# Tail and head rework of the raw-Bass conditional-residual kernel: DMA'd bias for the last five rows, split final store, finer first loads, reordered SBUF allocation

A Trainium2 kernel in raw Bass, reviewed for correctness before it was run.

## The reference

~~~python
import numpy as np
import jax
import jax.numpy as jnp
def _softmax(x, axis=-1):
    return jax.nn.softmax(x, axis=axis)
def _gelu(x):
    return jax.nn.gelu(x, approximate=True)
def _silu(x):
    return jax.nn.silu(x)
def _sigmoid(x):
    return jax.nn.sigmoid(x)
def _layernorm(x, axis=-1, eps=1e-05):
    m = jnp.mean(x, axis=axis, keepdims=True)
    v = jnp.var(x, axis=axis, keepdims=True)
    return (x - m) / jnp.sqrt(v + eps)
def _scatter_add(tgt, idx, src, axis=0):
    return tgt.at[idx].add(src)
def _segment_sum(src, seg, n):
    return jax.ops.segment_sum(src, seg, n)
kernel_name = 'mk_cond_resid_d2_seqx_r2_655991'
def setup_inputs(seed: int=0):
    np.random.seed(seed)
    _w = jnp.asarray
    def _rec_inputs():
        import jax
        import jax.numpy as jnp
        _rk = jax.random.key(seed)
        x = -0.0003929 + 0.9999 * jax.random.normal(jax.random.fold_in(_rk, 1), (64, 128, 512), jnp.float32)
        _lenS = 128 - jax.random.randint(jax.random.fold_in(_rk, 7), (64,), 0, max(1, 128 // 4) + 1, jnp.int32)
        _lenS2 = 128 - jax.random.randint(jax.random.fold_in(_rk, 8), (64,), 0, max(1, 128 // 4) + 1, jnp.int32)
        itok_B_0_2 = jax.random.randint(jax.random.fold_in(_rk, 11), (64,), 0, 3, jnp.int32)
        itok_B_0_63 = jax.random.randint(jax.random.fold_in(_rk, 12), (64,), 0, 64, jnp.int32)
        return (x, itok_B_0_2, itok_B_0_63)
    x, itok_B_0_2, itok_B_0_63 = _rec_inputs()
    def _L0_cond_setup():
        import jax, jax.numpy as jnp
        import numpy as np
        NEG_INF = -1e+30
        key = jax.random.key(seed)
        k1, k2, k3, k4, k5 = jax.random.split(key, 5)
        B, S, D, A = (16, 512, 512, 128)
        hidden = jax.random.normal(k1, (B, S, D), dtype=jnp.float32)
        W1 = jax.random.normal(k2, (D, A), dtype=jnp.float32) / np.sqrt(D)
        b1 = jax.random.normal(k3, (A,), dtype=jnp.float32) * 0.01
        v = jax.random.normal(k4, (A,), dtype=jnp.float32) / np.sqrt(A)
        prompt_type_ids = jax.random.randint(k5, (B,), 0, 3, dtype=jnp.int32)
        return {'hidden': hidden, 'W1': W1, 'b1': b1, 'v': v, 'prompt_type_ids': prompt_type_ids}
    _L0_cond_all = _L0_cond_setup()
    _L0_cond_in = {k: v for k, v in _L0_cond_all.items() if k in ('W1', 'b1', 'v')}
    del _L0_cond_all
    def _L1_cond_setup():
        import jax, jax.numpy as jnp
        import numpy as np
        NUM_CATEGORIES = 64
        INPUT_DIM = 512
        HIDDEN_DIM = 512
        B = 128
        S = 64
        key = jax.random.key(seed)
        kx, kc, kw = jax.random.split(key, 3)
        x = jax.random.normal(kx, (B, S, INPUT_DIM), dtype=jnp.float32)
        cat_ids = jax.random.randint(kc, (B,), 0, NUM_CATEGORIES, dtype=jnp.int32)
        W = 0.02 * jax.random.normal(kw, (NUM_CATEGORIES, INPUT_DIM, HIDDEN_DIM), dtype=jnp.float32)
        b = jnp.zeros((NUM_CATEGORIES, HIDDEN_DIM), dtype=jnp.float32)
        return {'x': x, 'cat_ids': cat_ids, 'W': W, 'b': b}
    _L1_cond_all = _L1_cond_setup()
    _L1_cond_in = {k: v for k, v in _L1_cond_all.items() if k in ('W', 'b')}
    del _L1_cond_all
    return {'x': x, 'itok_B_0_2': itok_B_0_2, 'itok_B_0_63': itok_B_0_63, 'L0_cond_W1': _L0_cond_in['W1'], 'L0_cond_b1': _L0_cond_in['b1'], 'L0_cond_v': _L0_cond_in['v'], 'L1_cond_W': _L1_cond_in['W'], 'L1_cond_b': _L1_cond_in['b']}
def reference(x, itok_B_0_2, itok_B_0_63, L0_cond_W1, L0_cond_b1, L0_cond_v, L1_cond_W, L1_cond_b):
    import jax
    import jax.numpy as jnp
    def _L0_cond_ref(hidden, W1, b1, v, prompt_type_ids):
        import jax, jax.numpy as jnp
        import numpy as np
        NEG_INF = -1e+30
        B, S, D = hidden.shape
        attn_in = jnp.tanh(jnp.einsum('bsd,da->bsa', hidden, W1) + b1)
        scores = jnp.einsum('bsa,a->bs', attn_in, v)
        idx = jnp.arange(S)
        j = idx[:, None]
        l = idx[None, :]
        prefix_m = l <= j
        postfix_m = l >= j
        cloze_m = l != j
        pt = prompt_type_ids[:, None, None]
        mask = jnp.where(pt == 0, prefix_m[None], jnp.where(pt == 1, postfix_m[None], cloze_m[None]))
        masked_scores = jnp.where(mask, scores[:, None, :], NEG_INF)
        p = jax.nn.softmax(masked_scores, axis=-1)
        cnt = jnp.sum(mask, axis=-1).astype(hidden.dtype)
        pooled = jnp.einsum('bjl,bld->bjd', p, hidden) / cnt[..., None]
        return pooled
    def _L1_cond_ref(x, cat_ids, W, b):
        import jax, jax.numpy as jnp
        import numpy as np
        NUM_CATEGORIES = 64
        INPUT_DIM = 512
        HIDDEN_DIM = 512
        B = 128
        S = 64
        selected_W = W[cat_ids]
        selected_b = b[cat_ids]
        out = jnp.einsum('bsd,bdh->bsh', x, selected_W) + selected_b[:, None, :]
        return out
    x = x + _L0_cond_ref(x, L0_cond_W1, L0_cond_b1, L0_cond_v, itok_B_0_2)
    x = x + _L1_cond_ref(x, itok_B_0_63, L1_cond_W, L1_cond_b)
    return x
_drawn_inputs = setup_inputs
def setup_inputs(seed=0):
    import zlib
    import numpy as np
    out = dict(_drawn_inputs(seed))
    spreads = {'L1_cond_b': (0.0, 0.1)}
    factors = {'L0_cond_W1': 4.115, 'L0_cond_b1': 8.0, 'L0_cond_v': 3.449}
    for name, (base, spread) in spreads.items():
        noise = np.random.default_rng([zlib.crc32(name.encode()), seed]).standard_normal(out[name].shape)
        drawn = base * np.exp(spread * noise) if base else spread * noise
        out[name] = jnp.asarray(drawn.astype(out[name].dtype))
    for name, factor in factors.items():
        out[name] = (out[name] * factor).astype(out[name].dtype)
    return out
~~~

## The kernel before

This version passed the check below.

~~~python
from contextlib import ExitStack
import concourse.bass as bass
from concourse import mybir
ALU = mybir.AluOpType
ACT = mybir.ActivationFunctionType
AXIS_X = mybir.AxisListType.X
F32 = mybir.dt.float32
F32R = mybir.dt.float32r
BF16 = mybir.dt.bfloat16
I32 = mybir.dt.int32
MASKED = -1e30
def program(nc, xg, ids, w1, w, bias, out):
    GROUPS, P, DC, GS = xg.shape
    A = w1.shape[1] // DC
    C = w.shape[0]
    D = w.shape[3]
    S = P
    G = GS // S
    B = GROUPS * G
    assert A == P and w1.shape[1] == DC * A + 2 and D == DC * P and C == P // 2
    HALF = DC // 2
    NX, NT, NW, NH, NL, NZ, NO, NY = 3, 2, 5, 4, 3, 3, 4, 5
    RAW = G
    ctx = ExitStack()
    with ctx:
        def sb(name, shape, dt):
            return ctx.enter_context(nc.sbuf_tensor(name, shape, dt))
        def bank(name):
            return ctx.enter_context(nc.psum_tensor(name, [P, 512], F32))
        def sem(name):
            return ctx.enter_context(nc.semaphore(name))
        w1_hi = sb("w1_hi", [P, DC, A], F32R)
        w1_lo = sb("w1_lo", [P, DC, A], F32R)
        b_both = sb("b_both", [P, D], F32R)
        mix_hi = [sb(f"mix_hi{i}", [P, G, S], F32R) for i in range(2)]
        mix_lo = [sb(f"mix_lo{i}", [P, G, S], F32R) for i in range(2)]
        probs = sb("probs", [P, G, S], F32)
        av_hi = sb("av_hi", [P, GS], F32R)
        av_lo = sb("av_lo", [P, GS], F32R)
        z_hi = [sb(f"z_hi{i}", [P, D], F32R) for i in range(NZ)]
        z_lo = [sb(f"z_lo{i}", [P, D], F32R) for i in range(NZ)]
        ident = sb("ident", [P, P], F32)
        ones = sb("ones", [P, P], F32R)
        warm = sb("warm", [P, 256], BF16)
        one_hot = sb("one_hot", [P, B], F32R)
        seen = sb("seen", [P, B], F32)
        xT_hi = [sb(f"xT_hi{i}", [P, DC, GS], F32R) for i in range(NT)]
        xT_lo = [sb(f"xT_lo{i}", [P, DC, GS], F32R) for i in range(NT)]
        w_hi = [sb(f"w_hi{i}", [P, DC, D], F32R) for i in range(NH)]
        w_lo = [sb(f"w_lo{i}", [P, DC, D], F32R) for i in range(NL)]
        w_raw = [sb(f"w_raw{i}", [P, DC, D], F32) for i in range(NW)]
        x_raw = [sb(f"x_raw{i}", [P, DC, GS], F32) for i in range(NX)]
        out_sb = [sb(f"out_sb{i}", [P, D], F32) for i in range(NO)]
        attn = sb("attn", [P, GS], F32)
        b_raw = sb("b_raw", [P, D], F32)
        is_prefix = sb("is_prefix", [P, B], F32)
        is_postfix = sb("is_postfix", [P, B], F32)
        cat_high = sb("cat_high", [P, B], F32)
        row_prefix = sb("row_prefix", [1, B], F32)
        row_postfix = sb("row_postfix", [1, B], F32)
        type_row = sb("type_row", [1, B], I32)
        ids_row = sb("ids_row", [1, 2 * B], I32)
        ids_all = sb("ids_all", [P, 2 * B], F32)
        cat_all = ids_all[:, 0:B]
        type_all = ids_all[:, B:2 * B]
        mask = [sb(f"mask{i}", [P, G, S], BF16) for i in range(2)]
        penalty = sb("penalty", [P, 3, S], BF16)
        ids_bf = sb("ids_bf", [1, 2 * B], BF16)
        ones_bf = sb("ones_bf", [1, P], BF16)
        w1_pack = sb("w1_pack", [P, DC * A + 2], F32)
        w1_raw = w1_pack[:, 0:DC * A].rearrange("p (c a) -> p c a", c=DC)
        b1_col = w1_pack[:, DC * A:DC * A + 1]
        v_col = w1_pack[:, DC * A + 1:DC * A + 2]
        neg_max = sb("neg_max", [P, G], F32)
        row_sum = sb("row_sum", [P, G], F32)
        row_div = sb("row_div", [P, G], F32)
        row_scale = sb("row_scale", [P, G], F32)
        row_i = sb("row_i", [P, 3], I32)
        row_f = sb("row_f", [P, 3], F32)
        table = sb("table", [P, 1], F32)
        ps_y = [bank(f"ps_y{i}") for i in range(NY)]
        ps_pre = bank("ps_pre")
        ps_scores = bank("ps_scores")
        ps_pT = bank("ps_pT")
        ids_in = sem("ids_in")
        w1_in = sem("w1_in")
        ids_bf_ready = sem("ids_bf_ready")
        ids_spread = sem("ids_spread")
        ids_ready = sem("ids_ready")
        b_low_in = sem("b_low_in")
        b_high_in = sem("b_high_in")
        x0_in = [sem(f"x0_in{h}") for h in range(2)]
        x_in = [sem(f"x_in{i}") for i in range(NX)]
        w_in = [sem(f"w_in{i}") for i in range(NW)]
        out_stored = [sem(f"out_stored{i}") for i in range(NO)]
        pool_step = sem("pool_step")
        consts_ready = sem("consts_ready")
        warm_ready = sem("warm_ready")
        ones_ready = sem("ones_ready")
        setup_step = sem("setup_step")
        kinds_step = sem("kinds_step")
        kinds_ready = sem("kinds_ready")
        row_f_ready = sem("row_f_ready")
        seen_ready = sem("seen_ready")
        w1_hi_ready = sem("w1_hi_ready")
        w1_lo_ready = sem("w1_lo_ready")
        b_hi_ready = sem("b_hi_ready")
        bias_ready = sem("bias_ready")
        wi_ready = sem("wi_ready")
        w_hi_ready = sem("w_hi_ready")
        w_lo_ready = sem("w_lo_ready")
        xT_hi_ready = sem("xT_hi_ready")
        xT_lo_ready = sem("xT_lo_ready")
        pre_done = sem("pre_done")
        attn_ready = sem("attn_ready")
        av_hi_ready = sem("av_hi_ready")
        av_lo_ready = sem("av_lo_ready")
        scores_done = sem("scores_done")
        mask_ready = sem("mask_ready")
        neg_max_ready = sem("neg_max_ready")
        exp_ready = sem("exp_ready")
        div_ready = sem("div_ready")
        scale_ready = sem("scale_ready")
        probs_ready = sem("probs_ready")
        probsT_done = sem("probsT_done")
        mix_hi_ready = sem("mix_hi_ready")
        mix_lo_ready = sem("mix_lo_ready")
        xw_done = sem("xw_done")
        z_hi_ready = sem("z_hi_ready")
        z_lo_ready = sem("z_lo_ready")
        pz_done = sem("pz_done")
        out_ready = sem("out_ready")
        block = ctx.enter_context(nc.Block())
        halves = [slice(h * HALF, (h + 1) * HALF) for h in range(2)]
        def w_count(k):
            return k - RAW + 1
        def wi_count(k):
            return {3: 6, 4: 5}.get(k, k + 2)
        @block.sync
        def _(sp):
            def load_w(k):
                cat = sp.value_load(ids_row[0:1, k:k + 1], min_val=0, max_val=C - 1)
                if k - NW >= RAW:
                    sp.wait_ge(w_lo_ready, w_count(k - NW))
                elif k >= NW:
                    sp.wait_ge(xw_done, k - NW + 1)
                sp.dma_start(w_raw[k % NW][:], w[bass.ds(cat, 1)].rearrange("a p c h -> p (a c) h"))\
                    .then_inc(w_in[k % NW], 16)
            def load_x(g):
                if g == NX:
                    sp.wait_ge(xw_done, RAW)
                elif g > NX:
                    sp.wait_ge(xT_lo_ready, g - NX)
                    sp.wait_ge(pre_done, g - NX + 1)
                sp.dma_start(x_raw[g % NX][:], xg[g]).then_inc(x_in[g % NX], 16)
            def store(k):
                sp.wait_ge(out_ready, k + 1)
                sp.dma_start(out[k], out_sb[k % NO][:]).then_inc(out_stored[k % NO], 16)
            sp.dma_start(ids_row[:], ids.rearrange("(a n) -> a n", a=1)).then_inc(ids_in, 16)
            for h, c in enumerate(halves):
                sp.dma_start(x_raw[0][:, c, :], xg[0][:, c, :]).then_inc(x0_in[h], 16)
            sp.wait_ge(ids_in, 16)
            sp.wait_ge(x0_in[1], 16)
            load_w(1)
            load_w(2)
            load_x(1)
            load_w(4)
            load_w(3)
            load_w(5)
            sp.dma_start(b_raw[0:C, :], bias).then_inc(b_low_in, 16)
            sp.dma_start(b_raw[C:P, :], bias).then_inc(b_high_in, 16)
            load_x(2)
            load_w(6)
            for t in range(B + 3):
                g, b = t // G, t % G
                if t >= 3:
                    store(t - 3)
                if b == 3 and g + 3 < GROUPS:
                    load_x(g + 3)
                if t + 2 + NW < B:
                    load_w(t + 2 + NW)
            for slot in range(NO):
                sp.wait_ge(out_stored[slot], 16 * (B // NO + (1 if slot < B % NO else 0)))
        @block.gpsimd
        def _(pool):
            def mask_group(g):
                if g >= 2:
                    pool.wait_ge(neg_max_ready, g - 1)
                for i in range(G):
                    kind = pool.value_load(type_row[0:1, G * g + i:G * g + i + 1], min_val=0, max_val=2)
                    last = nc.gpsimd.tensor_copy(mask[g % 2][:, i:i + 1, :], penalty[:, bass.ds(kind, 1), :])
                last.then_inc(mask_ready, 1)
            nc.gpsimd.memset(ident[:], 0.0).then_inc(pool_step, 1)
            nc.gpsimd.memset(penalty[:], 0.0).then_inc(pool_step, 1)
            pool.wait_ge(pool_step, 2)
            nc.gpsimd.affine_select(out=ident[:], in_=ident[:], compare_op=ALU.not_equal, fill=1.0, base=0,
                                    pattern=[[-1, P]], channel_multiplier=1).then_inc(consts_ready, 1)
            nc.gpsimd.affine_select(out=penalty[:, 0, :], in_=penalty[:, 0, :], compare_op=ALU.is_ge,
                                    fill=MASKED, base=0, pattern=[[-1, S]], channel_multiplier=1)\
                .then_inc(consts_ready, 1)
            nc.gpsimd.affine_select(out=penalty[:, 1, :], in_=penalty[:, 1, :], compare_op=ALU.is_ge,
                                    fill=MASKED, base=0, pattern=[[1, S]], channel_multiplier=-1)\
                .then_inc(consts_ready, 1)
            nc.gpsimd.affine_select(out=penalty[:, 2, :], in_=penalty[:, 2, :], compare_op=ALU.not_equal,
                                    fill=MASKED, base=0, pattern=[[-1, S]], channel_multiplier=1)\
                .then_inc(consts_ready, 1)
            nc.gpsimd.iota(row_i[:, 0:1], pattern=[[0, 1]], base=2 - S, channel_multiplier=1)\
                .then_inc(consts_ready, 1)
            nc.gpsimd.iota(row_i[:, 1:2], pattern=[[0, 1]], base=1, channel_multiplier=-1)\
                .then_inc(consts_ready, 1)
            nc.gpsimd.iota(row_i[:, 2:3], pattern=[[0, 1]], base=0, channel_multiplier=1)\
                .then_inc(consts_ready, 1)
            pool.wait_ge(consts_ready, 7)
            pool.wait_ge(kinds_ready, 1)
            mask_group(0)
            mask_group(1)
            pool.wait_ge(seen_ready, 1)
            for g in range(GROUPS):
                pool.wait_ge(exp_ready, g + 1)
                if g >= 1:
                    pool.wait_ge(scale_ready, g)
                nc.gpsimd.tensor_tensor(row_div[:], row_sum[:], seen[:, G * g:G * (g + 1)], ALU.mult)\
                    .then_inc(div_ready, 1)
                if g + 2 < GROUPS:
                    mask_group(g + 2)
        @block.scalar
        def _(act):
            def split_xT_hi(g):
                act.wait_ge(x_in[g % NX], 16 * (g // NX + (1 if g % NX else 0)))
                if g > NT:
                    act.wait_ge(xw_done, G * (g - NT + 1))
                nc.scalar.activation(xT_hi[g % NT][:], x_raw[g % NX][:], ACT.Copy).then_inc(xT_hi_ready, 1)
            def split_w_hi(k):
                act.wait_ge(wi_ready, wi_count(k))
                if k - NH >= RAW:
                    act.wait_ge(xw_done, k - NH + 1)
                nc.scalar.activation(w_hi[k % NH][:], w_raw[k % NW][:], ACT.Copy).then_inc(w_hi_ready, 1)
            def tanh_group(g):
                act.wait_ge(pre_done, g + 1)
                if g >= 1:
                    act.wait_ge(scores_done, g)
                nc.scalar.activation(attn[:], ps_pre[:], ACT.Tanh, bias=b1_col).then_inc(attn_ready, 1)
                act.wait_ge(attn_ready, g + 1)
                nc.scalar.activation(av_hi[:], attn[:], ACT.Copy, scale=v_col).then_inc(av_hi_ready, 1)
            def exp_group(g):
                act.wait_ge(neg_max_ready, g + 1)
                if g >= 1:
                    act.wait_ge(probsT_done, g)
                for i in range(G):
                    last = nc.scalar.activation(probs[:, i, :], ps_scores[:, i * S:(i + 1) * S], ACT.Exp,
                                                bias=neg_max[:, i:i + 1], scale=-1.0, accum_out=row_sum[:, i:i + 1])
                last.then_inc(exp_ready, 1)
            def scale_group(g):
                act.wait_ge(scale_ready, g + 1)
                for i in range(G):
                    last = nc.scalar.activation(probs[:, i, :], probs[:, i, :], ACT.Copy, scale=row_scale[:, i:i + 1])
                last.then_inc(probs_ready, 1)
            def split_mix_hi(g):
                act.wait_ge(probsT_done, g + 1)
                if g >= 2:
                    act.wait_ge(pz_done, G * (g - 1))
                nc.scalar.activation(mix_hi[g % 2][:], ps_pT[:].rearrange("p (b j) -> p b j", b=G), ACT.Copy)\
                    .then_inc(mix_hi_ready, 1)
            def split_z_hi(k):
                act.wait_ge(xw_done, k + 1)
                if k >= NZ:
                    act.wait_ge(pz_done, k - NZ + 1)
                nc.scalar.activation(z_hi[k % NZ][:], ps_y[k % NY][:], ACT.Copy).then_inc(z_hi_ready, 1)
            def copy_out(k):
                act.wait_ge(pz_done, k + 1)
                if k >= NO:
                    act.wait_ge(out_stored[k % NO], 16 * (k // NO))
                nc.scalar.activation(out_sb[k % NO][:], ps_y[k % NY][:], ACT.Copy).then_inc(out_ready, 1)
            act.dma_start(w1_pack[:], w1).then_inc(w1_in, 16)
            act.wait_ge(warm_ready, 1)
            nc.scalar.activation(table[:], warm[:, 0:1], ACT.Tanh)
            act.wait_ge(ids_in, 16)
            cat_0 = act.value_load(ids_row[0:1, 0:1], min_val=0, max_val=C - 1)
            act.dma_start(w_raw[0][:], w[bass.ds(cat_0, 1)].rearrange("a p c h -> p (a c) h")).then_inc(w_in[0], 16)
            act.wait_ge(w1_in, 16)
            nc.scalar.activation(w1_hi[:], w1_raw, ACT.Copy).then_inc(w1_hi_ready, 1)
            tanh_group(0)
            split_z_hi(0)
            exp_group(0)
            scale_group(0)
            split_xT_hi(1)
            split_z_hi(1)
            split_w_hi(4)
            split_z_hi(2)
            split_mix_hi(0)
            tanh_group(1)
            act.wait_ge(b_low_in, 16)
            act.wait_ge(b_high_in, 16)
            nc.scalar.activation(b_both[:], b_raw[:], ACT.Copy).then_inc(b_hi_ready, 1)
            split_w_hi(5)
            split_xT_hi(2)
            exp_group(1)
            split_z_hi(3)
            copy_out(0)
            scale_group(1)
            split_w_hi(6)
            split_mix_hi(1)
            split_z_hi(4)
            copy_out(1)
            copy_out(2)
            split_w_hi(7)
            split_z_hi(5)
            split_w_hi(8)
            tanh_group(2)
            copy_out(3)
            split_w_hi(9)
            for k in range(G + 3, B + 3):
                g, b = k // G, k % G
                if k <= B:
                    split_z_hi(k - 1)
                if b == 0 and g < GROUPS:
                    scale_group(g)
                if b == 1 and g < GROUPS:
                    split_mix_hi(g)
                if b == 2 and g + 1 < GROUPS:
                    tanh_group(g + 1)
                if b == 3 and k + 3 < B:
                    split_w_hi(k + 3)
                if b == 3 and g + 1 < GROUPS:
                    exp_group(g + 1)
                copy_out(k - 3)
                if b == 0 and g + 1 < GROUPS:
                    split_xT_hi(g + 1)
                if b != 3 and k + 3 < B:
                    split_w_hi(k + 3)
        @block.vector
        def _(dve):
            eye = ident[:].rearrange("p (a j) -> p a j", a=1)
            def diagonal(slot):
                return w_raw[slot][:].rearrange("p c (i j) -> p (c i) j", j=P)[:, ::DC + 1, :]
            def add_identity_0(h):
                dve.wait_ge(w_in[0], 16)
                blocks = diagonal(0)[:, halves[h], :]
                nc.vector.tensor_tensor(blocks, blocks, eye.to_broadcast([P, HALF, P]), ALU.add).then_inc(wi_ready, 1)
            def add_identity(k):
                dve.wait_ge(w_in[k % NW], 16 * (k // NW + 1))
                nc.vector.tensor_tensor(diagonal(k % NW), diagonal(k % NW), eye.to_broadcast([P, DC, P]), ALU.add)\
                    .then_inc(wi_ready, 1)
            def split_xT_lo(g):
                dve.wait_ge(xT_hi_ready, g)
                nc.vector.tensor_tensor(xT_lo[g % NT][:], x_raw[g % NX][:], xT_hi[g % NT][:].bitcast(F32),
                                        ALU.subtract).then_inc(xT_lo_ready, 1)
            def split_w_lo(k):
                dve.wait_ge(w_hi_ready, w_count(k))
                if k - NL >= RAW:
                    dve.wait_ge(xw_done, k - NL + 1)
                nc.vector.tensor_tensor(w_lo[k % NL][:], w_raw[k % NW][:], w_hi[k % NH][:].bitcast(F32),
                                        ALU.subtract).then_inc(w_lo_ready, 1)
            def split_av_lo(g):
                dve.wait_ge(av_hi_ready, g + 1)
                nc.vector.scalar_tensor_tensor(av_lo[:], attn[:], v_col, av_hi[:].bitcast(F32),
                                               ALU.mult, ALU.subtract).then_inc(av_lo_ready, 1)
            def max_group(g):
                dve.wait_ge(scores_done, g + 1)
                dve.wait_ge(mask_ready, g + 1)
                for i in range(G):
                    cell = ps_scores[:, i * S:(i + 1) * S]
                    last = nc.vector.tensor_tensor_reduce(cell, cell, mask[g % 2][:, i, :], -1.0, 3e38, ALU.add, ALU.min,
                                                          accum_out=neg_max[:, i:i + 1])
                last.then_inc(neg_max_ready, 1)
            def row_scale_group(g):
                dve.wait_ge(div_ready, g + 1)
                nc.vector.reciprocal(row_scale[:], row_div[:]).then_inc(scale_ready, 1)
            def split_mix_lo(g):
                dve.wait_ge(mix_hi_ready, g + 1)
                nc.vector.tensor_tensor(mix_lo[g % 2][:], ps_pT[:].rearrange("p (b j) -> p b j", b=G),
                                        mix_hi[g % 2][:].bitcast(F32), ALU.subtract).then_inc(mix_lo_ready, 1)
            def split_z_lo(k):
                dve.wait_ge(z_hi_ready, k + 1)
                nc.vector.tensor_tensor(z_lo[k % NZ][:], ps_y[k % NY][:], z_hi[k % NZ][:].bitcast(F32),
                                        ALU.subtract).then_inc(z_lo_ready, 1)
            nc.vector.memset(warm[:], 0.0).then_inc(warm_ready, 1)
            nc.vector.memset(ones_bf[:], 1.0).then_inc(ones_ready, 1)
            nc.vector.memset(ones[:].bitcast(F32), 1.0).then_inc(ones_ready, 1)
            dve.wait_ge(ids_in, 16)
            nc.vector.tensor_copy(ids_bf[:], ids_row[:]).then_inc(ids_bf_ready, 1)
            dve.wait_ge(ids_bf_ready, 1)
            nc.vector.tensor_scalar(row_prefix[:], ids_bf[:, B:2 * B], 0.0, -2.0, ALU.is_equal, ALU.mult)\
                .then_inc(kinds_step, 1)
            nc.vector.tensor_scalar(row_postfix[:], ids_bf[:, B:2 * B], 1.0, -1.0, ALU.is_equal, ALU.mult)\
                .then_inc(kinds_step, 1)
            dve.wait_ge(kinds_step, 2)
            nc.vector.scalar_tensor_tensor(type_row[:], row_prefix[:], 2.0, row_postfix[:], ALU.add, ALU.add)\
                .then_inc(kinds_ready, 1)
            dve.wait_ge(ids_spread, 1)
            nc.vector.tensor_copy(ids_all[:], ps_pT[:, 0:2 * B]).then_inc(ids_ready, 1)
            dve.wait_ge(consts_ready, 7)
            nc.vector.tensor_copy(row_f[:], row_i[:]).then_inc(row_f_ready, 1)
            dve.wait_ge(ids_ready, 1)
            nc.vector.tensor_scalar(is_prefix[:], type_all, 0.0, None, ALU.is_equal).then_inc(setup_step, 1)
            nc.vector.tensor_scalar(is_postfix[:], type_all, 1.0, None, ALU.is_equal).then_inc(setup_step, 1)
            dve.wait_ge(row_f_ready, 1)
            dve.wait_ge(setup_step, 2)
            nc.vector.tensor_scalar(is_prefix[:], is_prefix[:], row_f[:, 0:1], float(S - 1), ALU.mult, ALU.add)\
                .then_inc(setup_step, 1)
            dve.wait_ge(setup_step, 3)
            nc.vector.scalar_tensor_tensor(seen[:], is_postfix[:], row_f[:, 1:2], is_prefix[:],
                                           ALU.mult, ALU.add).then_inc(seen_ready, 1)
            nc.vector.tensor_scalar(cat_high[:], cat_all, float(C), row_f[:, 2:3], ALU.add, ALU.is_equal)\
                .then_inc(setup_step, 1)
            dve.wait_ge(setup_step, 4)
            nc.vector.scalar_tensor_tensor(one_hot[:], cat_all, row_f[:, 2:3], cat_high[:],
                                           ALU.is_equal, ALU.add).then_inc(bias_ready, 1)
            dve.wait_ge(w1_hi_ready, 1)
            nc.vector.tensor_tensor(w1_lo[:], w1_raw, w1_hi[:].bitcast(F32), ALU.subtract)\
                .then_inc(w1_lo_ready, 1)
            add_identity_0(0)
            add_identity_0(1)
            split_av_lo(0)
            add_identity(1)
            max_group(0)
            add_identity(2)
            split_z_lo(0)
            row_scale_group(0)
            add_identity(4)
            split_xT_lo(1)
            add_identity(3)
            split_w_lo(4)
            add_identity(5)
            split_z_lo(1)
            split_mix_lo(0)
            split_av_lo(1)
            dve.wait_ge(b_hi_ready, 1)
            nc.vector.tensor_tensor(b_both[C:P, :], b_raw[C:P, :], b_both[C:P, :].bitcast(F32), ALU.subtract)\
                .then_inc(bias_ready, 1)
            split_z_lo(2)
            max_group(1)
            split_w_lo(5)
            add_identity(6)
            row_scale_group(1)
            split_xT_lo(2)
            split_z_lo(3)
            add_identity(7)
            split_w_lo(6)
            split_mix_lo(1)
            split_z_lo(4)
            add_identity(8)
            split_w_lo(7)
            add_identity(9)
            split_av_lo(2)
            split_z_lo(5)
            split_w_lo(8)
            add_identity(10)
            for k in range(G + 3, B + 1):
                g, b = k // G, k % G
                if b == 3 and g + 1 < GROUPS:
                    max_group(g + 1)
                if b == 1 and g + 1 < GROUPS:
                    split_xT_lo(g + 1)
                if k + 2 < B:
                    split_w_lo(k + 2)
                if b == 1 and g < GROUPS:
                    split_mix_lo(g)
                if b == 2 and g + 1 < GROUPS:
                    split_av_lo(g + 1)
                split_z_lo(k - 1)
                if k + 4 < B:
                    add_identity(k + 4)
                if b == 3 and g + 1 < GROUPS:
                    row_scale_group(g + 1)
        @block.tensor
        def _(pe):
            def hidden_raw(g):
                if g == 0:
                    pe.wait_ge(w1_in, 16)
                else:
                    pe.wait_ge(attn_ready, g)
                    pe.wait_ge(x_in[g], 16)
                for c in range(DC):
                    if g == 0 and c % HALF == 0:
                        pe.wait_ge(x0_in[c // HALF], 16)
                    last = nc.tensor.matmul(ps_pre[:], w1_pack[:, c * A:(c + 1) * A], x_raw[g][:, c, :],
                                            start=(c == 0), stop=(c == DC - 1))
                last.then_inc(pre_done, 1)
            def hidden(g):
                passes = [(w1_hi, xT_hi), (w1_hi, xT_lo), (w1_lo, xT_hi)]
                pe.wait_ge(attn_ready, g)
                pe.wait_ge(xT_lo_ready, g)
                pe.wait_ge(w1_lo_ready, 1)
                for c in range(DC):
                    for i, (wp, xp) in enumerate(passes):
                        last = nc.tensor.matmul(ps_pre[:], wp[:, c, :], xp[g % NT][:, c, :],
                                                start=(c == 0 and i == 0), stop=(c == DC - 1 and i == 2))
                last.then_inc(pre_done, 1)
            def scores_group(g):
                pe.wait_ge(av_hi_ready, g + 1)
                if g >= 1:
                    pe.wait_ge(exp_ready, g)
                nc.tensor.matmul(ps_scores[:], ones[:], av_hi[:], start=True, stop=False)
                pe.wait_ge(av_lo_ready, g + 1)
                nc.tensor.matmul(ps_scores[:], ones[:], av_lo[:], start=False, stop=True).then_inc(scores_done, 1)
            def transpose_probs(g):
                pe.wait_ge(probs_ready, g + 1)
                if g >= 1:
                    pe.wait_ge(mix_lo_ready, g)
                for i in range(G):
                    last = nc.tensor.transpose(ps_pT[:, i * S:(i + 1) * S], probs[:, i, :], ident[:])
                last.then_inc(probsT_done, 1)
            def xw_raw(k):
                for c in range(DC):
                    if k == 0 and c % HALF == 0:
                        pe.wait_ge(wi_ready, c // HALF + 1)
                    elif k >= 1 and c == 0:
                        pe.wait_ge(wi_ready, wi_count(k))
                    last = nc.tensor.matmul(ps_y[k][:], x_raw[0][:, c, k * S:(k + 1) * S], w_raw[k][:, c, :],
                                            start=(c == 0), stop=(c == DC - 1))
                last.then_inc(xw_done, 1)
            def xw(k):
                y, xs, q = ps_y[k % NY], slice((k % G) * S, (k % G + 1) * S), (k // G) % NT
                if k >= NY:
                    pe.wait_ge(out_ready, k - NY + 1)
                pe.wait_ge(w_lo_ready, w_count(k))
                if k == RAW:
                    pe.wait_ge(xT_lo_ready, 1)
                for c in range(DC):
                    nc.tensor.matmul(y[:], xT_hi[q][:, c, xs], w_hi[k % NH][:, c, :], start=(c == 0), stop=False)
                    nc.tensor.matmul(y[:], xT_hi[q][:, c, xs], w_lo[k % NL][:, c, :], start=False, stop=False)
                    last = nc.tensor.matmul(y[:], xT_lo[q][:, c, xs], w_hi[k % NH][:, c, :],
                                            start=False, stop=(c == DC - 1))
                last.then_inc(xw_done, 1)
            def pz(k):
                g, b = k // G, k % G
                y = ps_y[k % NY]
                pe.wait_ge(z_lo_ready, k + 1)
                pe.wait_ge(mix_lo_ready, g + 1)
                mh, ml = mix_hi[g % 2][:, b, :], mix_lo[g % 2][:, b, :]
                nc.tensor.matmul(y[:], mh, z_hi[k % NZ][:], start=False, stop=False, skip_group_check=True)
                nc.tensor.matmul(y[:], ml, z_hi[k % NZ][:], start=False, stop=False, skip_group_check=True)
                nc.tensor.matmul(y[:], mh, z_lo[k % NZ][:], start=False, stop=False, skip_group_check=True)
                nc.tensor.matmul(y[:], one_hot[:, k:k + 1].to_broadcast([P, P]), b_both[:],
                                 start=False, stop=True, skip_group_check=True).then_inc(pz_done, 1)
            def warm_up(products):
                for _ in range(products):
                    nc.tensor.matmul(ps_y[NY - 1][:, 0:256], warm[:, 0:P], warm[:], start=True, stop=True)
            pe.wait_ge(warm_ready, 1)
            warm_up(9)
            pe.wait_ge(ones_ready, 2)
            pe.wait_ge(ids_bf_ready, 1)
            nc.tensor.matmul(ps_pT[:, 0:2 * B], ones_bf[:], ids_bf[:], start=True, stop=True)\
                .then_inc(ids_spread, 1)
            warm_up(10)
            hidden_raw(0)
            pe.wait_ge(consts_ready, 7)
            xw_raw(0)
            scores_group(0)
            xw_raw(1)
            xw_raw(2)
            transpose_probs(0)
            hidden_raw(1)
            xw_raw(3)
            scores_group(1)
            pe.wait_ge(bias_ready, 2)
            pz(0)
            pz(1)
            for k in range(G, B + 2):
                g, b = k // G, k % G
                if k < B:
                    xw(k)
                pz(k - 2)
                if k < B and b == 0:
                    transpose_probs(g)
                if b == 1 and g + 1 < GROUPS:
                    hidden(g + 1)
                if b == 2 and g + 1 < GROUPS:
                    scores_group(g + 1)
_INS = ["x", "itok_B_0_2", "itok_B_0_63", "L0_cond_W1", "L0_cond_b1", "L0_cond_v", "L1_cond_W", "L1_cond_b"]
def kernel(**inputs):
    import numpy as np
    import concourse.bacc as bacc
    from concourse.bass_utils import run_bass_kernel_spmd
    nc = bacc.Bacc("TRN2", target_bir_lowering=False, num_devices=1)
    given = {name: np.asarray(inputs[name]) for name in _INS}
    B, S, D = given["x"].shape
    shape = given["x"].shape
    given["x"] = given["x"].reshape(B // 4, 4, S, D // 128, 128).transpose(0, 4, 3, 1, 2)\
        .reshape(B // 4, 128, D // 128, 4 * S)
    w1 = given.pop("L0_cond_W1")
    w1 = w1.reshape(D // 128, 128, w1.shape[1]).transpose(1, 0, 2).reshape(128, -1)
    given["W1_b1_v"] = np.concatenate([w1, given.pop("L0_cond_b1")[:, None], given.pop("L0_cond_v")[:, None]], axis=1)
    given["ids"] = np.concatenate([given.pop("itok_B_0_63"), given.pop("itok_B_0_2")])
    w = given["L1_cond_W"]
    given["L1_cond_W"] = w.reshape(w.shape[0], D // 128, 128, w.shape[2]).transpose(0, 2, 1, 3)
    arrays, args = {}, []
    for name in ("x", "ids", "W1_b1_v", "L1_cond_W", "L1_cond_b"):
        a = np.ascontiguousarray(given[name])
        arrays[f"in_{name}"] = a
        args.append(nc.dram_tensor(f"in_{name}", a.shape, mybir.dt.from_np(a.dtype), kind="ExternalInput").ap())
    out = nc.dram_tensor("out", shape, F32, kind="ExternalOutput").ap()
    program(nc, *args, out)
    r = run_bass_kernel_spmd(nc, [arrays], core_ids=[0])
    return r.results[0]["out"]
~~~

## The change

The change shortens both ends of the pipeline. At the start, x group 0 arrives in four chunk DMAs and the first weight in two halves, each with its own semaphore, so the first products begin sooner. At the end, the last five rows drop the one-hot bias matmul. Their bias row is broadcast into `out_sb` by DMA, VectorE adds the PSUM result to it, and the last row is stored in two column halves from two queues. For the very last row, TensorE starts the two `z_hi` products as soon as `z_hi` exists and waits for `z_lo` only before the product that uses it.

~~~diff
--- before.py
+++ after.py
@@ -19,8 +19,9 @@
     B = GROUPS * G
     assert A == P and w1.shape[1] == DC * A + 2 and D == DC * P and C == P // 2
     HALF = DC // 2
     NX, NT, NW, NH, NL, NZ, NO, NY = 3, 2, 5, 4, 3, 3, 4, 5
+    LATE = NY
     RAW = G
     ctx = ExitStack()
     with ctx:
         def sb(name, shape, dt):
@@ -28,56 +29,56 @@
         def bank(name):
             return ctx.enter_context(nc.psum_tensor(name, [P, 512], F32))
         def sem(name):
             return ctx.enter_context(nc.semaphore(name))
-        w1_hi = sb("w1_hi", [P, DC, A], F32R)
-        w1_lo = sb("w1_lo", [P, DC, A], F32R)
-        b_both = sb("b_both", [P, D], F32R)
+        x_raw = [sb(f"x_raw{i}", [P, DC, GS], F32) for i in range(NX)]
+        xT_hi = [sb(f"xT_hi{i}", [P, DC, GS], F32R) for i in range(NT)]
+        xT_lo = [sb(f"xT_lo{i}", [P, DC, GS], F32R) for i in range(NT)]
+        w_raw = [sb(f"w_raw{i}", [P, DC, D], F32) for i in range(NW)]
+        w_hi = [sb(f"w_hi{i}", [P, DC, D], F32R) for i in range(NH)]
+        w_lo = [sb(f"w_lo{i}", [P, DC, D], F32R) for i in range(NL)]
+        z_hi = [sb(f"z_hi{i}", [P, D], F32R) for i in range(NZ)]
+        z_lo = [sb(f"z_lo{i}", [P, D], F32R) for i in range(NZ)]
+        out_sb = [sb(f"out_sb{i}", [P, D], F32) for i in range(NO)]
+        attn = sb("attn", [P, GS], F32)
+        av_hi = sb("av_hi", [P, GS], F32R)
+        av_lo = sb("av_lo", [P, GS], F32R)
+        probs = sb("probs", [P, G, S], F32)
         mix_hi = [sb(f"mix_hi{i}", [P, G, S], F32R) for i in range(2)]
         mix_lo = [sb(f"mix_lo{i}", [P, G, S], F32R) for i in range(2)]
-        probs = sb("probs", [P, G, S], F32)
-        av_hi = sb("av_hi", [P, GS], F32R)
-        av_lo = sb("av_lo", [P, GS], F32R)
-        z_hi = [sb(f"z_hi{i}", [P, D], F32R) for i in range(NZ)]
-        z_lo = [sb(f"z_lo{i}", [P, D], F32R) for i in range(NZ)]
-        ident = sb("ident", [P, P], F32)
-        ones = sb("ones", [P, P], F32R)
-        warm = sb("warm", [P, 256], BF16)
-        one_hot = sb("one_hot", [P, B], F32R)
-        seen = sb("seen", [P, B], F32)
-        xT_hi = [sb(f"xT_hi{i}", [P, DC, GS], F32R) for i in range(NT)]
-        xT_lo = [sb(f"xT_lo{i}", [P, DC, GS], F32R) for i in range(NT)]
-        w_hi = [sb(f"w_hi{i}", [P, DC, D], F32R) for i in range(NH)]
-        w_lo = [sb(f"w_lo{i}", [P, DC, D], F32R) for i in range(NL)]
-        w_raw = [sb(f"w_raw{i}", [P, DC, D], F32) for i in range(NW)]
-        x_raw = [sb(f"x_raw{i}", [P, DC, GS], F32) for i in range(NX)]
-        out_sb = [sb(f"out_sb{i}", [P, D], F32) for i in range(NO)]
-        attn = sb("attn", [P, GS], F32)
-        b_raw = sb("b_raw", [P, D], F32)
-        is_prefix = sb("is_prefix", [P, B], F32)
-        is_postfix = sb("is_postfix", [P, B], F32)
-        cat_high = sb("cat_high", [P, B], F32)
-        row_prefix = sb("row_prefix", [1, B], F32)
-        row_postfix = sb("row_postfix", [1, B], F32)
-        type_row = sb("type_row", [1, B], I32)
-        ids_row = sb("ids_row", [1, 2 * B], I32)
-        ids_all = sb("ids_all", [P, 2 * B], F32)
-        cat_all = ids_all[:, 0:B]
-        type_all = ids_all[:, B:2 * B]
-        mask = [sb(f"mask{i}", [P, G, S], BF16) for i in range(2)]
-        penalty = sb("penalty", [P, 3, S], BF16)
-        ids_bf = sb("ids_bf", [1, 2 * B], BF16)
-        ones_bf = sb("ones_bf", [1, P], BF16)
+        neg_max = sb("neg_max", [P, G], F32)
+        row_sum = sb("row_sum", [P, G], F32)
+        row_div = sb("row_div", [P, G], F32)
+        row_scale = sb("row_scale", [P, G], F32)
         w1_pack = sb("w1_pack", [P, DC * A + 2], F32)
         w1_raw = w1_pack[:, 0:DC * A].rearrange("p (c a) -> p c a", c=DC)
         b1_col = w1_pack[:, DC * A:DC * A + 1]
         v_col = w1_pack[:, DC * A + 1:DC * A + 2]
-        neg_max = sb("neg_max", [P, G], F32)
-        row_sum = sb("row_sum", [P, G], F32)
-        row_div = sb("row_div", [P, G], F32)
-        row_scale = sb("row_scale", [P, G], F32)
+        w1_hi = sb("w1_hi", [P, DC, A], F32R)
+        w1_lo = sb("w1_lo", [P, DC, A], F32R)
+        ident = sb("ident", [P, P], F32)
+        mask = [sb(f"mask{i}", [P, G, S], BF16) for i in range(2)]
+        penalty = sb("penalty", [P, 3, S], BF16)
+        ones = sb("ones", [P, P], F32R)
+        warm = sb("warm", [P, 256], BF16)
+        b_raw = sb("b_raw", [P, D], F32)
+        b_both = sb("b_both", [P, D], F32R)
+        ids_row = sb("ids_row", [1, 2 * B], I32)
+        ids_bf = sb("ids_bf", [1, 2 * B], BF16)
+        ones_bf = sb("ones_bf", [1, P], BF16)
+        ids_all = sb("ids_all", [P, 2 * B], F32)
+        cat_all = ids_all[:, 0:B]
+        type_all = ids_all[:, B:2 * B]
+        is_prefix = sb("is_prefix", [P, B], F32)
+        is_postfix = sb("is_postfix", [P, B], F32)
+        row_prefix = sb("row_prefix", [1, B], F32)
+        row_postfix = sb("row_postfix", [1, B], F32)
+        type_row = sb("type_row", [1, B], I32)
+        cat_high = sb("cat_high", [P, B], F32)
+        one_hot = sb("one_hot", [P, B], F32R)
         row_i = sb("row_i", [P, 3], I32)
         row_f = sb("row_f", [P, 3], F32)
+        seen = sb("seen", [P, B], F32)
         table = sb("table", [P, 1], F32)
         ps_y = [bank(f"ps_y{i}") for i in range(NY)]
         ps_pre = bank("ps_pre")
         ps_scores = bank("ps_scores")
@@ -88,9 +89,10 @@
         ids_spread = sem("ids_spread")
         ids_ready = sem("ids_ready")
         b_low_in = sem("b_low_in")
         b_high_in = sem("b_high_in")
-        x0_in = [sem(f"x0_in{h}") for h in range(2)]
+        x0_in = [sem(f"x0_in{c}") for c in range(DC)]
+        w0_in = [sem(f"w0_in{h}") for h in range(2)]
         x_in = [sem(f"x_in{i}") for i in range(NX)]
         w_in = [sem(f"w_in{i}") for i in range(NW)]
         out_stored = [sem(f"out_stored{i}") for i in range(NO)]
         pool_step = sem("pool_step")
@@ -129,10 +131,13 @@
         z_hi_ready = sem("z_hi_ready")
         z_lo_ready = sem("z_lo_ready")
         pz_done = sem("pz_done")
         out_ready = sem("out_ready")
+        late_bias_in = [sem(f"late_bias_in{i}") for i in range(LATE)]
+        late_ready = sem("late_ready")
         block = ctx.enter_context(nc.Block())
         halves = [slice(h * HALF, (h + 1) * HALF) for h in range(2)]
+        column_halves = [slice(h * (D // 2), (h + 1) * (D // 2)) for h in range(2)]
         def w_count(k):
             return k - RAW + 1
         def wi_count(k):
             return {3: 6, 4: 5}.get(k, k + 2)
@@ -155,13 +160,24 @@
                 sp.dma_start(x_raw[g % NX][:], xg[g]).then_inc(x_in[g % NX], 16)
             def store(k):
                 sp.wait_ge(out_ready, k + 1)
                 sp.dma_start(out[k], out_sb[k % NO][:]).then_inc(out_stored[k % NO], 16)
+            def load_late_bias(k):
+                cat = sp.value_load(ids_row[0:1, k:k + 1], min_val=0, max_val=C - 1)
+                sp.wait_ge(out_stored[k % NO], 16 * (k // NO))
+                sp.dma_start(out_sb[k % NO][:], bias[bass.ds(cat, 1), :].to_broadcast([P, D]))\
+                    .then_inc(late_bias_in[k - (B - LATE)], 16)
+            def store_late(k):
+                sp.wait_ge(late_ready, k - (B - LATE) + 1)
+                sp.dma_start(out[k], out_sb[k % NO][:]).then_inc(out_stored[k % NO], 16)
             sp.dma_start(ids_row[:], ids.rearrange("(a n) -> a n", a=1)).then_inc(ids_in, 16)
+            for c in range(DC):
+                sp.dma_start(x_raw[0][:, c, :], xg[0][:, c, :]).then_inc(x0_in[c], 16)
+            sp.wait_ge(ids_in, 16)
+            cat_0 = sp.value_load(ids_row[0:1, 0:1], min_val=0, max_val=C - 1)
             for h, c in enumerate(halves):
-                sp.dma_start(x_raw[0][:, c, :], xg[0][:, c, :]).then_inc(x0_in[h], 16)
-            sp.wait_ge(ids_in, 16)
-            sp.wait_ge(x0_in[1], 16)
+                sp.dma_start(w_raw[0][:, c, :], w[bass.ds(cat_0, 1), :, c, :].rearrange("a p c h -> p (a c) h"))\
+                    .then_inc(w0_in[h], 16)
             load_w(1)
             load_w(2)
             load_x(1)
             load_w(4)
@@ -172,16 +188,24 @@
             load_x(2)
             load_w(6)
             for t in range(B + 3):
                 g, b = t // G, t % G
-                if t >= 3:
+                if 3 <= t < B - LATE + 3:
                     store(t - 3)
+                elif t >= 3 and t - 3 < B - 1:
+                    store_late(t - 3)
+                if B - LATE <= t < B:
+                    load_late_bias(t)
                 if b == 3 and g + 3 < GROUPS:
                     load_x(g + 3)
                 if t + 2 + NW < B:
                     load_w(t + 2 + NW)
+            sp.wait_ge(late_ready, LATE)
+            sp.dma_start(out[B - 1][:, column_halves[0]], out_sb[(B - 1) % NO][:, column_halves[0]])\
+                .then_inc(out_stored[(B - 1) % NO], 16)
             for slot in range(NO):
-                sp.wait_ge(out_stored[slot], 16 * (B // NO + (1 if slot < B % NO else 0)))
+                halved = 1 if slot == (B - 1) % NO else 0
+                sp.wait_ge(out_stored[slot], 16 * (B // NO + (1 if slot < B % NO else 0) + halved))
         @block.gpsimd
         def _(pool):
             def mask_group(g):
                 if g >= 2:
@@ -273,11 +297,8 @@
                 nc.scalar.activation(out_sb[k % NO][:], ps_y[k % NY][:], ACT.Copy).then_inc(out_ready, 1)
             act.dma_start(w1_pack[:], w1).then_inc(w1_in, 16)
             act.wait_ge(warm_ready, 1)
             nc.scalar.activation(table[:], warm[:, 0:1], ACT.Tanh)
-            act.wait_ge(ids_in, 16)
-            cat_0 = act.value_load(ids_row[0:1, 0:1], min_val=0, max_val=C - 1)
-            act.dma_start(w_raw[0][:], w[bass.ds(cat_0, 1)].rearrange("a p c h -> p (a c) h")).then_inc(w_in[0], 16)
             act.wait_ge(w1_in, 16)
             nc.scalar.activation(w1_hi[:], w1_raw, ACT.Copy).then_inc(w1_hi_ready, 1)
             tanh_group(0)
             split_z_hi(0)
@@ -322,24 +343,28 @@
                 if b == 3 and k + 3 < B:
                     split_w_hi(k + 3)
                 if b == 3 and g + 1 < GROUPS:
                     exp_group(g + 1)
-                copy_out(k - 3)
+                if k - 3 < B - LATE:
+                    copy_out(k - 3)
                 if b == 0 and g + 1 < GROUPS:
                     split_xT_hi(g + 1)
                 if b != 3 and k + 3 < B:
                     split_w_hi(k + 3)
+            act.wait_ge(late_ready, LATE + 1)
+            act.dma_start(out[B - 1][:, column_halves[1]], out_sb[(B - 1) % NO][:, column_halves[1]])\
+                .then_inc(out_stored[(B - 1) % NO], 16)
         @block.vector
         def _(dve):
             eye = ident[:].rearrange("p (a j) -> p a j", a=1)
             def diagonal(slot):
                 return w_raw[slot][:].rearrange("p c (i j) -> p (c i) j", j=P)[:, ::DC + 1, :]
             def add_identity_0(h):
-                dve.wait_ge(w_in[0], 16)
+                dve.wait_ge(w0_in[h], 16)
                 blocks = diagonal(0)[:, halves[h], :]
                 nc.vector.tensor_tensor(blocks, blocks, eye.to_broadcast([P, HALF, P]), ALU.add).then_inc(wi_ready, 1)
             def add_identity(k):
-                dve.wait_ge(w_in[k % NW], 16 * (k // NW + 1))
+                dve.wait_ge(w_in[k % NW], 16 * (k // NW + (1 if k % NW else 0)))
                 nc.vector.tensor_tensor(diagonal(k % NW), diagonal(k % NW), eye.to_broadcast([P, DC, P]), ALU.add)\
                     .then_inc(wi_ready, 1)
             def split_xT_lo(g):
                 dve.wait_ge(xT_hi_ready, g)
@@ -373,8 +398,14 @@
             def split_z_lo(k):
                 dve.wait_ge(z_hi_ready, k + 1)
                 nc.vector.tensor_tensor(z_lo[k % NZ][:], ps_y[k % NY][:], z_hi[k % NZ][:].bitcast(F32),
                                         ALU.subtract).then_inc(z_lo_ready, 1)
+            def add_late_bias(k, columns):
+                dve.wait_ge(pz_done, k + 1)
+                dve.wait_ge(late_bias_in[k - (B - LATE)], 16)
+                for cols in columns:
+                    cell = out_sb[k % NO][:, cols]
+                    nc.vector.tensor_tensor(cell, ps_y[k % NY][:, cols], cell, ALU.add).then_inc(late_ready, 1)
             nc.vector.memset(warm[:], 0.0).then_inc(warm_ready, 1)
             nc.vector.memset(ones_bf[:], 1.0).then_inc(ones_ready, 1)
             nc.vector.memset(ones[:].bitcast(F32), 1.0).then_inc(ones_ready, 1)
             dve.wait_ge(ids_in, 16)
@@ -462,8 +493,12 @@
                 if k + 4 < B:
                     add_identity(k + 4)
                 if b == 3 and g + 1 < GROUPS:
                     row_scale_group(g + 1)
+                if k - 3 >= B - LATE:
+                    add_late_bias(k - 3, [slice(0, D)])
+            add_late_bias(B - 2, [slice(0, D)])
+            add_late_bias(B - 1, column_halves)
         @block.tensor
         def _(pe):
             def hidden_raw(g):
                 if g == 0:
@@ -471,10 +506,10 @@
                 else:
                     pe.wait_ge(attn_ready, g)
                     pe.wait_ge(x_in[g], 16)
                 for c in range(DC):
-                    if g == 0 and c % HALF == 0:
-                        pe.wait_ge(x0_in[c // HALF], 16)
+                    if g == 0:
+                        pe.wait_ge(x0_in[c], 16)
                     last = nc.tensor.matmul(ps_pre[:], w1_pack[:, c * A:(c + 1) * A], x_raw[g][:, c, :],
                                             start=(c == 0), stop=(c == DC - 1))
                 last.then_inc(pre_done, 1)
             def hidden(g):
@@ -525,16 +560,21 @@
                 last.then_inc(xw_done, 1)
             def pz(k):
                 g, b = k // G, k % G
                 y = ps_y[k % NY]
-                pe.wait_ge(z_lo_ready, k + 1)
+                pe.wait_ge(z_hi_ready if k == B - 1 else z_lo_ready, k + 1)
                 pe.wait_ge(mix_lo_ready, g + 1)
                 mh, ml = mix_hi[g % 2][:, b, :], mix_lo[g % 2][:, b, :]
                 nc.tensor.matmul(y[:], mh, z_hi[k % NZ][:], start=False, stop=False, skip_group_check=True)
                 nc.tensor.matmul(y[:], ml, z_hi[k % NZ][:], start=False, stop=False, skip_group_check=True)
-                nc.tensor.matmul(y[:], mh, z_lo[k % NZ][:], start=False, stop=False, skip_group_check=True)
-                nc.tensor.matmul(y[:], one_hot[:, k:k + 1].to_broadcast([P, P]), b_both[:],
-                                 start=False, stop=True, skip_group_check=True).then_inc(pz_done, 1)
+                if k == B - 1:
+                    pe.wait_ge(z_lo_ready, k + 1)
+                last = nc.tensor.matmul(y[:], mh, z_lo[k % NZ][:], start=False, stop=(k >= B - LATE),
+                                        skip_group_check=True)
+                if k < B - LATE:
+                    last = nc.tensor.matmul(y[:], one_hot[:, k:k + 1].to_broadcast([P, P]), b_both[:],
+                                            start=False, stop=True, skip_group_check=True)
+                last.then_inc(pz_done, 1)
             def warm_up(products):
                 for _ in range(products):
                     nc.tensor.matmul(ps_y[NY - 1][:, 0:256], warm[:, 0:P], warm[:], start=True, stop=True)
             pe.wait_ge(warm_ready, 1)
@@ -542,9 +582,9 @@
             pe.wait_ge(ones_ready, 2)
             pe.wait_ge(ids_bf_ready, 1)
             nc.tensor.matmul(ps_pT[:, 0:2 * B], ones_bf[:], ids_bf[:], start=True, stop=True)\
                 .then_inc(ids_spread, 1)
-            warm_up(10)
+            warm_up(7)
             hidden_raw(0)
             pe.wait_ge(consts_ready, 7)
             xw_raw(0)
             scores_group(0)
~~~

## The check

The check is the build for the chip, then a run in the instruction-level simulator with its race detector on. The run must end, and the outputs must be finite and agree with the reference within bounds. The ways it can end:

A. it passes
B. a data race: two accesses to the same memory (SBUF, PSUM or DRAM) that nothing orders, a PSUM bank conflict among them
C. a semaphore race: a wait that different increments can meet, or an increment or clear that is not ordered with a wait and can change what the wait sees
D. deadlock or hang: instructions wait on each other for ever, whether the build finds the cycle, the simulator stops, or the run times out
E. NaN or inf turns up in an output or on the way
F. wrong values: finite, but they differ from the reference by more than the check allows
G. a read of memory that was never written or still holds another tile's data, or an access out of bounds
H. the build refuses the kernel: no space, an operand or instruction that the hardware rules do not allow, or a check of the builder such as low-precision accumulation
I. the chip stops the program with an error

## The review, before the run

Constants: B=64, G=4, NO=4, NY=5, NW=5, NZ=3, LATE=5, so the late rows are 59..63.

**Least trusted: `pz(63)` and bank `ps_y[3]`.** The old wait in `pz`, `pe.wait_ge(z_lo_ready, k + 1)`, did two jobs. It said that `z_lo` was written. It also said that VectorE had finished reading `ps_y[k % NY]`, because `split_z_lo` computes `ps_y[k % NY][:] - z_hi`. The PE then accumulates into that same bank with `start=False`.

The new line is `pe.wait_ge(z_hi_ready if k == B - 1 else z_lo_ready, k + 1)`. For k=63 the PE waits only for `z_hi_ready >= 64`, then issues `matmul(y[:], mh, z_hi...)` and `matmul(y[:], ml, z_hi...)` into `ps_y[63 % 5] = ps_y[3]`. VectorE's `split_z_lo(63)` waits for the same `z_hi_ready >= 64` and reads `ps_y[3]`. One increment releases both.

Other possible orderings do not help:
- `mix_lo_ready >= 16` comes from `split_mix_lo(15)` at DVE k=61, before `split_z_lo(63)` at k=64.
- The preceding `pz(62)` gives only `z_lo_ready >= 63`.
- The later `pe.wait_ge(z_lo_ready, k + 1)` stands after the two writes.

A PE write and a DVE read of one bank, on the same partitions and columns, are therefore unordered. The Trainium skill's PSUM page calls this a bank collision, raised as an error rather than arbitrated. If the read came late, `z_lo` would also absorb part of the pooled product and row 63 would be wrong. The race detector should report it first.

**Checked and safe**
- PSUM reuse: `xw(63)` waits for `out_ready >= 59`. `copy_out` runs for 0..58, exactly 59 increments. Rows 59..63 use five distinct banks that are never reused.
- `late_ready`: rows 59..62 give 1..4 and row 63 gives 5 and 6. `store_late(k)` waits for k-58, SP's half store for 5, ACT's half for 6.
- `out_stored[3]`: stores 3,7,..,59 are 15 and the two halves of row 63 make 17. The final wait is 16*(16+0+1)=272. Other slots have 16 stores and wait for 256.
- `load_late_bias(k)`: 59 waits for 224 (14 stores through 55), 60 to 62 for 240 (through 56, 57, 58), 63 for 240 (through late store 59). Each required store is issued in an earlier SP trip. The slot's previous reader is done before the DMA overwrites it.
- `add_late_bias` waits for both `pz_done` and its own `late_bias_in`. One operand is in PSUM and one in SBUF, with in-place output of identical shape.
- Deadlock: at DVE k=62, `add_late_bias(59)` needs `pz(59)`, which needs only earlier DVE work. SP's `store_late(59)` at t=62 comes after bias loads 59..61. No cycle.
- `w_in[0]` now starts with weight 5; `16 * (k // NW + (1 if k % NW else 0))` gives 16 for k=5 and 32 for k=10. `load_w(5)` waits for `xw_done >= 1`.
- `w0_in[h]` covers chunks 2h and 2h+1, the same chunks `diagonal(0)[:, halves[h], :]` touches. The other half may still be loading, on disjoint bytes.
- `x0_in[c]` is waited on per chunk in `hidden_raw(0)`; later PE reads follow it.
- Dropping SP's `x0_in[1]` wait removes pacing only. `ids_in` still precedes each SP `value_load`.
- SBUF: the declarations are the same tensors in another order, so total size is unchanged apart from possible padding.
- Numerics: the late bias is added in fp32, no worse than the hi/lo matmul.

Chances: A 4%, B 89%, C 1%, D 1%, E 0.5%, F 2%, G 0.5%, H 1.5%, I 0.5%.

Forecast: B.

## The result

The version failed with a data race.

~~~text
PsumBankConflict: PSUM bank conflict (core 0): PE WRITE(ps_y3) and the earlier DVE READ(ps_y3) both use PSUM bank 3, partitions 0-31, and nothing orders them: the earlier instruction is DVE instruction #399 and engine PE is only synchronized with DVE instructions through #397. Two engines may not access one 2048-byte PSUM bank within the same 32-partition quadrant at the same time, reads included and whether or not their bytes overlap (here partitions 0-127 on DVE and 0-127 on PE): the bank is one single-ported RAM per partition and the hardware does not arbitrate. On trn2 the NEFF runs to completion and NRT reports TRAINIUM_NC_ERROR_TYPE_PSUM_COLLISION (NRT_EXEC_COMPLETED_WITH_ERR, code 1004), a colliding read can return corrupted data and a colliding Activation or DVE write is mostly dropped; measured for every pairing of a PE write, an Activation read or write and a DVE read or write in one block, clean across quadrants and across banks. Order the two with a semaphore wait, or put them on different banks. (neuron-cc's scheduler fences such pairs, in a pass concourse does not run; Tile serializes the accesses to each PSUM bank.)
Prior Instruction I-3961 : DVE TensorTensor wait:S[z_hi_ready]>=64 out=[dt.float32r@z_lo0_set:[[512, 128], [1, 512]]] in=[dt.float32@ps_y3_set:[[512, 128], [1, 512]], dt.float32@z_hi0_set:[[512, 128], [1, 512]]] op=AluOpType.subtract  update:S[z_lo_ready]++1
Current Instruction I-5632 :  PE Matmult wait:S[mix_lo_ready]>=16 out=[dt.float32@ps_y3_set:[[512, 128], [1, 512]]] in=[dt.float32r@z_hi0_set:[[512, 128], [1, 512]], dt.float32r@mix_hi1_set+384:[[512, 128], [1, 128]]] start_tensor_calc=False stop_tensor_calc=False tile_size=(128, 128) tile_position=(0, 0) 
~~~

## The repair

A later version passed the same check. Against the failing version:

~~~diff
--- before.py
+++ after.py
@@ -561,13 +561,11 @@
             def pz(k):
                 g, b = k // G, k % G
                 y = ps_y[k % NY]
-                pe.wait_ge(z_hi_ready if k == B - 1 else z_lo_ready, k + 1)
+                pe.wait_ge(z_lo_ready, k + 1)
                 pe.wait_ge(mix_lo_ready, g + 1)
                 mh, ml = mix_hi[g % 2][:, b, :], mix_lo[g % 2][:, b, :]
                 nc.tensor.matmul(y[:], mh, z_hi[k % NZ][:], start=False, stop=False, skip_group_check=True)
                 nc.tensor.matmul(y[:], ml, z_hi[k % NZ][:], start=False, stop=False, skip_group_check=True)
-                if k == B - 1:
-                    pe.wait_ge(z_lo_ready, k + 1)
                 last = nc.tensor.matmul(y[:], mh, z_lo[k % NZ][:], start=False, stop=(k >= B - LATE),
                                         skip_group_check=True)
                 if k < B - LATE:
~~~

## Which parts matter

Each of these was run through the same check:

- only the part of the repair at lines 564 to 564 (from `pe.wait_ge(z_hi_ready if k == B - 1 else z_lo_ready, k + 1)`) of the failing version: passed the check
- only the part of the repair at lines 569 to 570 (from `if k == B - 1:`) of the failing version: failed with a data race, as before

## Why

The fault is in `pz`, in the wait that guards the first accumulating products of the last row:

`pe.wait_ge(z_hi_ready if k == B - 1 else z_lo_ready, k + 1)`

`pz(k)` accumulates with `start=False` into `ps_y[k % NY]`, the bank that still holds the `xw(k)` result. Two engines read that result first. ScalarE copies it to `z_hi` in `split_z_hi`. VectorE then reads the same bank in `split_z_lo`, which subtracts `z_hi` from it.

Waiting on `z_lo_ready` therefore ordered two things: `z_lo` was written, and VectorE had finished reading the bank. Waiting on `z_hi_ready` covers only ScalarE's read.

With B=64 and k=63 the bank is `ps_y[63 % 5]`, that is `ps_y[3]`, and the `z` slot is 63 % 3 = 0. The order of events is as follows.

1. `split_z_hi(63)` finishes and raises `z_hi_ready` to 64.
2. That count releases `split_z_lo(63)` on VectorE, which waits on `z_hi_ready` for k+1 = 64 and reads `ps_y[3]`.
3. The same count releases `pz(63)` on TensorE. Its other wait, `mix_lo_ready >= 16`, is met by `split_mix_lo(15)`, which comes earlier in VectorE's program (k=61, against k=64 for `split_z_lo(63)`).
4. The products `mh, z_hi` and `ml, z_hi` write `ps_y[3]`. The second wait, `pe.wait_ge(z_lo_ready, k + 1)`, stands after both.

The message shows this pair. The prior instruction waits for `S[z_hi_ready]>=64`, writes `z_lo0` and reads `ps_y3`. The current one reads `z_hi0` and `mix_hi1_set+384`, which is group 15 in slot 1 with b = 3 (3 × 128 = 384). That makes it the first product of `pz(63)`.

TensorE's newest tie to VectorE before this point is `z_lo_ready >= 63`, from `pz(62)`. In code order VectorE then runs `add_late_bias(60)` and `split_z_lo(63)`. This fits the message's "#397" against "#399" if waits carry no number of their own, which the output does not show.

The line of the repair that cures the fault is the restored `pe.wait_ge(z_lo_ready, k + 1)` ahead of all the products; alone it passed. `z_lo_ready` is incremented by the subtraction itself, so reaching 64 means the read of the bank is over. This is a real order, not a silenced check.

Removing `if k == B - 1:` and its inner wait is tidying. Once the first wait asks for the same count, the inner wait holds nothing back. Taken alone, that removal leaves the early wait in place, and it failed with a data race as before.

The rest of the change has no part in the fault: the SBUF order, the chunked first loads, the shorter second warm-up, the DMA'd bias, the late adds and the split last store. All of it stands in the version that passed.

The evidence does not settle whether row 63 would have come out wrong in the simulator, since no output comparison is shown. It also does not show how much time the early start would have saved. The repaired wait gives that overlap up.

## On a chip

It could do harm on a chip: the Trainium skill's PSUM page says two engines on one bank and quadrant at once are not arbitrated, that the run ends with status 1004, and that colliding reads mostly return wrong data. By the code, even without a same-cycle collision, a late VectorE read would take in part of the pooled product, so `z_lo` and row 63 would be wrong. How often the two would overlap on hardware is not shown.

## The review in hindsight

The review named the line, the row, the bank and the letter before the run. The deciding step was asking what the old wait had guaranteed besides `z_lo`: "It also said that VectorE had finished reading `ps_y[k % NY]`". It then put numbers on it (k=63, `ps_y[3]`, `z_hi_ready >= 64`) and saw that "One increment releases both."

It also closed the other possible orders: `mix_lo_ready >= 16` is too early, `pz(62)` gives only 63, and the second wait stands after the writes. The tool's message agrees on the instruction pair, the bank and the two waits it prints (`z_hi_ready>=64` on VectorE, `mix_lo_ready>=16` on TensorE). The places it marked safe stand unchanged in the version that passed.

## What to carry to other kernels

When a wait is moved later or swapped for an earlier semaphore, list everything the old wait ordered: the data it announced, and also the end of the reads its producer made. An engine that accumulates in place into a PSUM bank must wait for every reader of the old contents, not only for the operands of its next product. Two engines released by the same semaphore count get no order between them from that count, so check whether they share a PSUM bank and quadrant, reads included.
